# A change to a kernel

A Trainium2 kernel in raw Bass. Each change is traced through the code before it is run; then its result is given, and at the end why.

## The inputs

The reference program's inputs, by name, type and shape:

~~~text
r_dense_proj: float32 [512, 128]
ids: int32 [512, 26]
tbl_0: float32 [1000, 128]
tbl_1: float32 [1000, 128]
tbl_2: float32 [1250, 128]
tbl_3: float32 [125000, 128]
tbl_4: float32 [12500, 128]
tbl_5: float32 [12500, 128]
tbl_6: float32 [1000, 128]
tbl_7: float32 [1000, 128]
tbl_8: float32 [12500, 128]
tbl_9: float32 [12500, 128]
tbl_10: float32 [12500, 128]
tbl_11: float32 [12500, 128]
tbl_12: float32 [12500, 128]
tbl_13: float32 [1250, 128]
tbl_14: float32 [12500, 128]
tbl_15: float32 [1250, 128]
tbl_16: float32 [12500, 128]
tbl_17: float32 [1250, 128]
tbl_18: float32 [1000, 128]
tbl_19: float32 [1000, 128]
tbl_20: float32 [1000, 128]
tbl_21: float32 [1000, 128]
tbl_22: float32 [1000, 128]
tbl_23: float32 [1000, 128]
tbl_24: float32 [1000, 128]
tbl_25: float32 [1000, 128]
W_top1: float32 [607, 512]
b_top1: float32 [512]
W_top2: float32 [512, 256]
b_top2: float32 [256]
W_top3: float32 [256, 1]
~~~

## The kernel

This version passes the check below.

~~~python
import concourse.bass as bass
from concourse import mybir
from contextlib import ExitStack
BATCH = 512
DIM = 128
TABLES = 26
VECS = TABLES + 1
TILE = 128
TILES = BATCH // TILE
HALF = TILE // 2
HID1 = 512
HID2 = 256
S1 = HID1 // 128
S2 = HID2 // 128
QUADS = 4
PER_QUAD = HALF // QUADS
CHUNKS = 4
LAYERS = [[(27, 23), (10, 7)],
          [(27, 0), (14, 11)],
          [(27, 4), (19, 15), (4, 0)],
          [(27, 8), (22, 19), (7, 3)]]
PICKED = 8
PICK_ROWS = 1000
PER_PART = 8
PICK_PARTS = PICK_ROWS // PER_PART
PIECE = PER_PART // 2
GATHERED = TABLES - PICKED
GROUPS = [(f, min(4, GATHERED - f)) for f in range(0, GATHERED, 4)]
NG = len(GROUPS)
WARM_UPS = 13
TURNS_AFTER = {2: [(0, 0)], 3: [(0, 1)], 4: [(0, 2), (0, 3)], 5: [(0, 4), (1, 0)], 6: [(1, 1)], 7: [(1, 2)]}
BATCHES = [(0, 256), (256, 128), (384, 128)]
def build_dlrm(nc, a, y_out):
    fp32 = mybir.dt.float32
    fp32r = mybir.dt.float32r
    fp16 = mybir.dt.float16
    bf16 = mybir.dt.bfloat16
    i32 = mybir.dt.int32
    ALU = mybir.AluOpType
    ACT = mybir.ActivationFunctionType
    ctx = ExitStack()
    with ctx:
        def sb(name, shape, dt=fp32):
            return ctx.enter_context(nc.sbuf_tensor(name, shape, dt))
        def bank(name):
            return ctx.enter_context(nc.psum_tensor(name, [128, 512], fp32))
        def sem(name):
            return ctx.enter_context(nc.semaphore(name))
        ids = sb("ids", [128, TILES, GATHERED], i32)
        rows = [sb(f"rows{i}", [128, GATHERED, DIM]) for i in range(2)]
        vecs = sb("vecs", [128, BATCH, VECS])
        dense = sb("dense", [128, BATCH])
        pairs = sb("pairs", [128, CHUNKS, BATCH])
        w1 = sb("w1", [128, CHUNKS, HID1])
        w1_dense = sb("w1_dense", [128, HID1])
        w1_dense2 = sb("w1_dense2", [128, 2, HID1])
        w2 = sb("w2", [128, S1, HID2])
        w3 = sb("w3", [128, S2])
        b1 = sb("b1", [128, S1])
        b2 = sb("b2", [128, S2])
        identity = sb("identity", [128, 128])
        h1 = sb("h1", [128, S1, 256])
        h2 = sb("h2", [128, S2, 256])
        y = sb("y", [1, BATCH])
        minus_first = sb("minus_first", [PICK_PARTS, 1])
        pick_ids = [sb(f"pick_ids{i}", [PICK_PARTS, BATCH], i32) for i in range(2)]
        offset = [sb(f"offset{i}", [PICK_PARTS, BATCH], fp16) for i in range(2)]
        table = [sb(f"table{i}", [PICK_PARTS, PER_PART, DIM]) for i in range(2)]
        table_hi = [sb(f"table_hi{i}", [PICK_PARTS, PER_PART, DIM], fp32r) for i in range(2)]
        table_lo = [sb(f"table_lo{i}", [PICK_PARTS, PER_PART, DIM], fp32r) for i in range(2)]
        distance = sb("distance", [PICK_PARTS, BATCH], fp16)
        warm = sb("warm", [1, 2])
        blank = sb("blank", [128, 512], bf16)
        one = sb("one", [PICK_PARTS, 1])
        minus_last = sb("minus_last", [PICK_PARTS, 1])
        onehot = [sb(f"onehot{i}", [PICK_PARTS, PIECE, BATCH], fp32r) for i in range(2)]
        turned = [bank(f"turned{i}") for i in range(2)]
        gram = [bank(f"gram{i}") for i in range(2)]
        shared = [bank(f"shared{i}") for i in range(2)]
        h2_sum = bank("h2_sum")
        y_sum = bank("y_sum")
        ids_in = sem("ids_in")
        first_in = sem("first_in")
        dense_in = sem("dense_in")
        w1_in = sem("w1_in")
        w1d_in = sem("w1d_in")
        w2_in = sem("w2_in")
        small_in = sem("small_in")
        pick_ids_in = [sem(f"pick_ids_in{i}") for i in range(2)]
        table_in = [sem(f"table_in{i}") for i in range(2)]
        rows_in = [[sem(f"rows_in{i}_{g}") for g in range(NG)] for i in range(2)]
        ident_zero = sem("ident_zero")
        ident_ready = sem("ident_ready")
        pairs_zero = sem("pairs_zero")
        w1_dense_ready = sem("w1_dense_ready")
        dense_placed = sem("dense_placed")
        table_hi_ready = sem("table_hi_ready")
        table_lo_ready = sem("table_lo_ready")
        offset_ready = sem("offset_ready")
        onehot_ready = sem("onehot_ready")
        distance_ready = sem("distance_ready")
        last_onehot_ready = sem("last_onehot_ready")
        warm_zero = sem("warm_zero")
        blank_zero = sem("blank_zero")
        piece_used = sem("piece_used")
        picked_placed = sem("picked_placed")
        turned_ready = sem("turned_ready")
        turned_placed = sem("turned_placed")
        gram_ready = sem("gram_ready")
        layer_act = sem("layer_act")
        layer_dve = sem("layer_dve")
        pairs_act = sem("pairs_act")
        pairs_dve = sem("pairs_dve")
        h1_sum_ready = sem("h1_sum_ready")
        h1_ready = sem("h1_ready")
        h2_sum_ready = sem("h2_sum_ready")
        h2_ready = sem("h2_ready")
        y_sum_ready = sem("y_sum_ready")
        y_ready = sem("y_ready")
        y_stored = sem("y_stored")
        block = ctx.enter_context(nc.Block())
        def load_pick_ids(eng, u):
            if u >= 2:
                eng.wait_ge(offset_ready, u - 1)
            eng.dma_start(pick_ids[u % 2][:, :], a["pick_ids"][u:u + 1, :].to_broadcast([PICK_PARTS, BATCH])
                          ).then_inc(pick_ids_in[u % 2], 16)
        def load_table(eng, u):
            if u >= 2:
                eng.wait_ge(table_hi_ready, u - 1)
                eng.wait_ge(table_lo_ready, u - 1)
            eng.dma_start(table[u % 2][:, :, :],
                          a[f"tbl_{GATHERED + u}"].rearrange("(p r) d -> p r d", r=PER_PART)
                          ).then_inc(table_in[u % 2], 16)
        @block.sync
        def _(sp):
            sp.dma_start(ids[:, :, :], a["ids"]).then_inc(ids_in, 16)
            load_table(sp, 0)
            load_pick_ids(sp, 1)
            load_table(sp, 1)
            sp.dma_start(dense[:, :], a["dense_t"]).then_inc(dense_in, 16)
            for u in range(2, PICKED):
                load_pick_ids(sp, u)
                load_table(sp, u)
            sp.dma_start(w1_dense2[:, :, :], a["w1_dense"]).then_inc(w1d_in, 16)
            sp.dma_start(w1[:, :, :], a["w1_pairs"]).then_inc(w1_in, 16)
            sp.dma_start(b1[:, :], a["b1"]).then_inc(small_in, 16)
            sp.dma_start(b2[:, :], a["b2"]).then_inc(small_in, 16)
            sp.dma_start(w3[:, :], a["w3"]).then_inc(small_in, 16)
            sp.dma_start(w2[:, :, :], a["w2"]).then_inc(w2_in, 16)
            sp.wait_ge(y_ready, len(BATCHES))
            sp.dma_start(y_out, y[:, :]).then_inc(y_stored, 16)
            sp.wait_ge(y_stored, 16)
        @block.gpsimd
        def _(pool):
            nc.gpsimd.memset(identity[:, :], 0.0).then_inc(ident_zero, 1)
            pool.wait_ge(ident_zero, 1)
            nc.gpsimd.affine_select(out=identity[:, :], in_=identity[:, :], compare_op=ALU.not_equal,
                                    fill=1.0, base=0, pattern=[[-1, 128]],
                                    channel_multiplier=1).then_inc(ident_ready, 1)
            pool.wait_ge(ids_in, 16)
            for t in range(TILES):
                for g, (f0, n) in enumerate(GROUPS):
                    if t >= 2:
                        pool.wait_ge(turned_ready, NG * (t - 2) + g + 1)
                    for f in range(f0, f0 + n):
                        pool.indirect_dma_start(
                            rows[t % 2][:, f, :], None, a[f"tbl_{f}"],
                            bass.IndirectOffsetOnAxis(ids[:, t, f:f + 1], 0)).then_inc(rows_in[t % 2][g], 16)
        @block.tensor
        def _(pe):
            def pick(u):
                if u >= 2:
                    pe.wait_ge(picked_placed, u - 1)
                for half in range(2):
                    for part in range(2):
                        if half == 0 and part == 0:
                            pe.wait_ge(table_hi_ready, u + 1)
                        if half == 0 and part == 1:
                            pe.wait_ge(table_lo_ready, u + 1)
                        side = (table_hi, table_lo)[part][u % 2]
                        for k in range(PIECE):
                            c = half * PIECE + k
                            if part == 0 and c < PER_PART - 1:
                                pe.wait_ge(onehot_ready, (PER_PART - 1) * u + c + 1)
                            elif part == 0:
                                pe.wait_ge(last_onehot_ready, u + 1)
                            last = nc.tensor.matmul(shared[u % 2][:, :], side[:, c, :], onehot[half][:, k, :],
                                                    start=c == 0 and part == 0,
                                                    stop=c == PER_PART - 1 and part == 1)
                    last.then_inc(piece_used, 1)
            def turn(t, g):
                k = t * NG + g
                f0, n = GROUPS[g]
                pe.wait_ge(rows_in[t % 2][g], 16 * n * (t // 2 + 1))
                if k >= 2:
                    pe.wait_ge(turned_placed, k - 1)
                for u in range(n):
                    last = nc.tensor.transpose(turned[k % 2][:, u * 128:(u + 1) * 128],
                                               rows[t % 2][:, f0 + u, :], identity[:, :])
                last.then_inc(turned_ready, 1)
            def products(t, half):
                if half == 0:
                    pe.wait_ge(turned_placed, NG * (t + 1))
                if t == 0 and half == 0:
                    pe.wait_ge(dense_placed, 1)
                    pe.wait_ge(picked_placed, PICKED)
                if t >= 1:
                    pe.wait_ge(pairs_act, 2 * t + half - 1)
                    pe.wait_ge(pairs_dve, 2 * t + half - 1)
                for i in range(PER_QUAD):
                    for j in range(QUADS):
                        x = vecs[:, t * TILE + half * HALF + PER_QUAD * j + i, :]
                        last = nc.tensor.matmul(gram[half][32 * j:32 * j + VECS, i * VECS:(i + 1) * VECS],
                                                x, x, start=True, stop=True)
                last.then_inc(gram_ready, 1)
            def layer1(b, slices=range(S1)):
                b0, n = BATCHES[b]
                cols = slice(b0, b0 + n)
                if b == 0:
                    pe.wait_ge(dense_in, 16)
                    pe.wait_ge(w1_in, 16)
                    pe.wait_ge(w1_dense_ready, 1)
                for s in slices:
                    if S1 * b + s >= 2:
                        pe.wait_ge(h1_ready, S1 * b + s - 1)
                    o = slice(s * 128, (s + 1) * 128)
                    out = shared[s % 2][:, (s // 2) * n:(s // 2) * n + n]
                    nc.tensor.matmul(out, w1_dense[:, o], dense[:, cols], start=True, stop=False)
                    if s == 0:
                        pe.wait_ge(pairs_act, (b0 + n) // HALF)
                        pe.wait_ge(pairs_dve, (b0 + n) // HALF)
                    for c in range(CHUNKS):
                        last = nc.tensor.matmul(out, w1[:, c, o], pairs[:, c, cols],
                                                start=False, stop=c == CHUNKS - 1)
                    last.then_inc(h1_sum_ready, 1)
            def layer2(b):
                b0, n = BATCHES[b]
                if b == 0:
                    pe.wait_ge(w2_in, 16)
                else:
                    pe.wait_ge(h2_ready, b)
                for o in range(S2):
                    for s in range(S1):
                        if o == 0:
                            pe.wait_ge(h1_ready, S1 * b + s + 1)
                        last = nc.tensor.matmul(h2_sum[:, o * n:(o + 1) * n],
                                                w2[:, s, o * 128:(o + 1) * 128], h1[:, s, b0 % 256:b0 % 256 + n],
                                                start=s == 0, stop=s == S1 - 1)
                last.then_inc(h2_sum_ready, 1)
            def layer3(b):
                b0, n = BATCHES[b]
                if b == 0:
                    pe.wait_ge(small_in, 48)
                else:
                    pe.wait_ge(y_ready, b)
                pe.wait_ge(h2_ready, b + 1)
                for o in range(S2):
                    last = nc.tensor.matmul(y_sum[0:1, 0:n], w3[:, o:o + 1], h2[:, o, b0 % 256:b0 % 256 + n],
                                            start=o == 0, stop=o == S2 - 1)
                last.then_inc(y_sum_ready, 1)
            pe.wait_ge(blank_zero, 1)
            for _ in range(WARM_UPS):
                nc.tensor.matmul(y_sum[:, :], blank[:, 0:128], blank[:, :], start=True, stop=True)
            for u in range(PICKED):
                pick(u)
                if u == 0:
                    pe.wait_ge(ident_ready, 1)
                for t, g in TURNS_AFTER.get(u, []):
                    turn(t, g)
            products(0, 0)
            turn(1, 3)
            products(0, 1)
            turn(1, 4)
            products(1, 0)
            products(1, 1)
            turn(2, 0)
            turn(2, 1)
            layer1(0, [0, 1])
            turn(2, 2)
            turn(2, 3)
            layer1(0, [2, 3])
            turn(2, 4)
            layer2(0)
            products(2, 0)
            turn(3, 0)
            turn(3, 1)
            products(2, 1)
            turn(3, 2)
            turn(3, 3)
            layer3(0)
            layer1(1, [0, 1])
            turn(3, 4)
            products(3, 0)
            products(3, 1)
            layer1(1, [2, 3])
            layer1(2, [0, 1])
            layer2(1)
            layer1(2, [2, 3])
            layer3(1)
            layer2(2)
            layer3(2)
        def place_pairs(eng, copy, h, js, layer_sem):
            def put(layer, q):
                rows_n, first = LAYERS[q][layer]
                for j in js:
                    src = gram[h % 2][32 * j:32 * j + rows_n, 0:PER_QUAD * VECS]
                    b0 = h * HALF + PER_QUAD * j
                    last = copy(pairs[32 * q:32 * q + rows_n, :, b0:b0 + PER_QUAD],
                                src.rearrange("n (i m) -> n m i", m=VECS)[:, first:first + CHUNKS, :])
                return last
            for q in range(QUADS):
                last = put(0, q)
            last.then_inc(layer_sem, 1)
            eng.wait_ge(layer_sem, 2 * h + 1)
            put(1, 2)
            put(1, 3).then_inc(layer_sem, 1)
            put(1, 0)
            put(1, 1)
            eng.wait_ge(layer_sem, 2 * h + 2)
            put(2, 2)
            return put(2, 3)
        @block.scalar
        def _(act):
            def place_turned(t, g):
                k = t * NG + g
                f0, n = GROUPS[g]
                act.wait_ge(turned_ready, k + 1)
                nc.scalar.copy(vecs[:, t * TILE:(t + 1) * TILE, 1 + f0:1 + f0 + n].rearrange("d b n -> d n b"),
                               turned[k % 2][:, 0:n * 128].rearrange("d (n b) -> d n b", n=n)
                               ).then_inc(turned_placed, 1)
            def find_offset(u):
                act.wait_ge(pick_ids_in[u % 2], 16 * (u // 2 + 1))
                if u >= 2:
                    act.wait_ge(onehot_ready, (PER_PART - 1) * (u - 1))
                nc.scalar.activation(offset[u % 2][:, :], pick_ids[u % 2][:, :], ACT.Identity,
                                     bias=minus_first[:, 0:1]).then_inc(offset_ready, 1)
            def last_chunk(u):
                if u == 0:
                    act.wait_ge(offset_ready, 1)
                else:
                    act.wait_ge(offset_ready, u + 1)
                    act.wait_ge(piece_used, 2 * u)
                    act.wait_ge(last_onehot_ready, u)
                nc.scalar.activation(distance[:, :], offset[u % 2][:, :], ACT.Abs, bias=minus_last[:, 0:1]
                                     ).then_inc(distance_ready, 1)
                act.wait_ge(distance_ready, u + 1)
                nc.scalar.activation(onehot[1][:, PIECE - 1, :], distance[:, :], ACT.Relu, bias=one[:, 0:1], scale=-1.0
                                     ).then_inc(last_onehot_ready, 1)
            def split_table(u):
                act.wait_ge(table_in[u % 2], 16 * (u // 2 + 1))
                if u >= 2:
                    act.wait_ge(piece_used, 2 * (u - 1))
                nc.scalar.copy(table_hi[u % 2][:, :, :], table[u % 2][:, :, :]).then_inc(table_hi_ready, 1)
            def place_picked(u):
                act.wait_ge(piece_used, 2 * (u + 1))
                nc.scalar.copy(vecs[:, :, 1 + GATHERED + u], shared[u % 2][:, :]).then_inc(picked_placed, 1)
            def act_pairs(h):
                act.wait_ge(gram_ready, h + 1)
                place_pairs(act, nc.scalar.copy, h, (0, 2), layer_act).then_inc(pairs_act, 1)
            def relu1(b, slices=range(S1)):
                b0, n = BATCHES[b]
                for s in slices:
                    act.wait_ge(h1_sum_ready, S1 * b + s + 1)
                    nc.scalar.activation(h1[:, s, b0 % 256:b0 % 256 + n], shared[s % 2][:, (s // 2) * n:(s // 2) * n + n],
                                         ACT.Relu, bias=b1[:, s:s + 1]).then_inc(h1_ready, 1)
            load_pick_ids(act, 0)
            act.dma_start(minus_first[:, :], a["minus_first"]).then_inc(first_in, 16)
            act.wait_ge(warm_zero, 3)
            nc.scalar.activation(warm[:, 1:2], warm[:, 0:1], ACT.Relu)
            split_table(0)
            last_chunk(0)
            act.wait_ge(first_in, 16)
            find_offset(1)
            split_table(1)
            act.wait_ge(dense_in, 16)
            nc.scalar.copy(vecs[:, :, 0], dense[:, :]).then_inc(dense_placed, 1)
            find_offset(2)
            for u in range(PICKED):
                if 1 <= u and u + 2 < PICKED:
                    find_offset(u + 2)
                place_picked(u)
                if u + 1 < PICKED:
                    last_chunk(u + 1)
                if u + 2 < PICKED:
                    split_table(u + 2)
                for t, g in TURNS_AFTER.get(u, []):
                    place_turned(t, g)
            act.wait_ge(pairs_zero, 1)
            act_pairs(0)
            place_turned(1, 3)
            place_turned(1, 4)
            act_pairs(1)
            act_pairs(2)
            act_pairs(3)
            place_turned(2, 0)
            place_turned(2, 1)
            act.wait_ge(small_in, 48)
            relu1(0, [0, 1])
            place_turned(2, 2)
            place_turned(2, 3)
            relu1(0, [2, 3])
            place_turned(2, 4)
            act_pairs(4)
            place_turned(3, 0)
            place_turned(3, 1)
            act_pairs(5)
            place_turned(3, 2)
            place_turned(3, 3)
            relu1(1, [0, 1])
            place_turned(3, 4)
            act_pairs(6)
            act_pairs(7)
            relu1(1, [2, 3])
            relu1(2)
        @block.vector
        def _(dve):
            def relu2(b):
                b0, n = BATCHES[b]
                dve.wait_ge(h2_sum_ready, b + 1)
                for o in range(S2):
                    last = nc.vector.tensor_scalar(h2[:, o, b0 % 256:b0 % 256 + n], h2_sum[:, o * n:(o + 1) * n],
                                                   b2[:, o:o + 1], 0.0, ALU.add, ALU.max)
                last.then_inc(h2_ready, 1)
            def place_y(b):
                b0, n = BATCHES[b]
                dve.wait_ge(y_sum_ready, b + 1)
                nc.vector.tensor_copy(y[:, b0:b0 + n], y_sum[0:1, 0:n]).then_inc(y_ready, 1)
            def dve_pairs(h):
                dve.wait_ge(gram_ready, h + 1)
                place_pairs(dve, nc.vector.tensor_copy, h, (1, 3), layer_dve).then_inc(pairs_dve, 1)
            def compare(u, half):
                if u >= 1:
                    dve.wait_ge(piece_used, 2 * (u - 1) + half + 1)
                for k in range(PIECE - half):
                    nc.vector.tensor_scalar(onehot[half][:, k, :], offset[u % 2][:, :], float(half * PIECE + k),
                                            None, ALU.is_equal).then_inc(onehot_ready, 1)
            nc.vector.memset(blank[:, :], 0.0).then_inc(blank_zero, 1)
            nc.vector.memset(warm[:, :], 0.0).then_inc(warm_zero, 1)
            nc.vector.memset(one[:, :], 1.0).then_inc(warm_zero, 1)
            nc.vector.memset(minus_last[:, :], 1.0 - PER_PART).then_inc(warm_zero, 1)
            nc.vector.memset(pairs[:, :, :], 0.0).then_inc(pairs_zero, 1)
            dve.wait_ge(pick_ids_in[0], 16)
            dve.wait_ge(first_in, 16)
            nc.vector.tensor_scalar(offset[0][:, :], pick_ids[0][:, :], minus_first[:, 0:1], None,
                                    ALU.add).then_inc(offset_ready, 1)
            for u in range(PICKED):
                dve.wait_ge(offset_ready, u + 1)
                compare(u, 0)
                dve.wait_ge(table_hi_ready, u + 1)
                if u >= 2:
                    dve.wait_ge(piece_used, 2 * (u - 1))
                nc.vector.tensor_tensor(table_lo[u % 2][:, :, :], table[u % 2][:, :, :],
                                        table_hi[u % 2][:, :, :].bitcast(fp32), ALU.subtract).then_inc(table_lo_ready, 1)
                compare(u, 1)
            dve.wait_ge(w1d_in, 16)
            nc.vector.tensor_tensor(w1_dense[:, :], w1_dense2[:, 0, :], w1_dense2[:, 1, :],
                                    ALU.add).then_inc(w1_dense_ready, 1)
            dve.wait_ge(pairs_zero, 1)
            for h in range(4):
                dve_pairs(h)
            dve.wait_ge(small_in, 48)
            relu2(0)
            dve_pairs(4)
            dve_pairs(5)
            place_y(0)
            dve_pairs(6)
            dve_pairs(7)
            relu2(1)
            place_y(1)
            relu2(2)
            place_y(2)
def kernel(**inputs):
    import numpy as _np
    import concourse.bacc as _bacc
    from concourse import mybir as _mybir
    from concourse.bass_utils import run_bass_kernel_spmd as _run
    x = {k: _np.asarray(v) for k, v in inputs.items()}
    W1 = x["W_top1"]
    row_of = {}
    for n in range(VECS):
        for m in range(n + 1, VECS):
            row_of[n, m] = DIM + len(row_of)
    n_pairs = len(row_of)
    w1_pairs = _np.zeros((128, CHUNKS, HID1), W1.dtype)
    for q in range(QUADS):
        for c in range(CHUNKS):
            for n in range(VECS):
                m = [first for rows_n, first in LAYERS[q] if n < rows_n][-1] + c
                k = row_of.pop((min(n, m), max(n, m)), None)
                if k is not None:
                    w1_pairs[32 * q + n, c] = W1[k]
    assert not row_of
    ids = x["ids"]
    arrays = {
        "ids": ids[:, :GATHERED].reshape(TILES, 128, GATHERED).transpose(1, 0, 2),
        "pick_ids": ids[:, GATHERED:].T,
        "minus_first": -PER_PART * _np.arange(PICK_PARTS, dtype=_np.float32)[:, None],
        "dense_t": x["r_dense_proj"].T,
        "w1_dense": _np.stack([W1[:DIM], W1[DIM + n_pairs:]], axis=1),
        "w1_pairs": w1_pairs,
        "w2": x["W_top2"].reshape(S1, 128, HID2).transpose(1, 0, 2),
        "w3": x["W_top3"].reshape(S2, 128).T,
        "b1": x["b_top1"].reshape(S1, 128).T,
        "b2": x["b_top2"].reshape(S2, 128).T,
    }
    for f in range(TABLES):
        arrays[f"tbl_{f}"] = x[f"tbl_{f}"]
    nc = _bacc.Bacc("TRN2", target_bir_lowering=False, num_devices=1)
    arrays = {k: _np.ascontiguousarray(v) for k, v in arrays.items()}
    aps = {k: nc.dram_tensor(f"in_{k}", v.shape, _mybir.dt.from_np(v.dtype), kind="ExternalInput").ap()
           for k, v in arrays.items()}
    y_out = nc.dram_tensor("out_y", (BATCH, 1), _mybir.dt.float32, kind="ExternalOutput").ap()
    build_dlrm(nc, aps, y_out.rearrange("b o -> o b"))
    r = _run(nc, [{f"in_{k}": v for k, v in arrays.items()}], core_ids=[0])
    return r.results[0]["out_y"]
~~~

## The check

Each version is built for the chip and then run in the instruction-level simulator with its race detector on. The run must end, and the outputs must be finite and agree with the reference within bounds. A version can fail by a data race, a semaphore race, a deadlock, NaN or inf, wrong values, a read of memory that it has not written, or a refusal by the build. The simulator fills memory that was never written with NaN and refuses most reads of bytes that still belong to an earlier tile.

## Change 1, to the kernel above

~~~diff
--- before.py
+++ after.py
@@ -29,7 +29,10 @@
 NG = len(GROUPS)
 WARM_UPS = 13
 TURNS_AFTER = {2: [(0, 0)], 3: [(0, 1)], 4: [(0, 2), (0, 3)], 5: [(0, 4), (1, 0)], 6: [(1, 1)], 7: [(1, 2)]}
+PASSES = [(0, 256), (256, 128), (384, 64), (448, 64)]
 BATCHES = [(0, 256), (256, 128), (384, 128)]
+LAST_PASS = [max(p for p, (p0, _) in enumerate(PASSES) if p0 < b0 + n) for b0, n in BATCHES]
+H_COLS = 256
 def build_dlrm(nc, a, y_out):
     fp32 = mybir.dt.float32
     fp32r = mybir.dt.float32r
@@ -59,8 +62,8 @@
         b1 = sb("b1", [128, S1])
         b2 = sb("b2", [128, S2])
         identity = sb("identity", [128, 128])
-        h1 = sb("h1", [128, S1, 256])
-        h2 = sb("h2", [128, S2, 256])
+        h1 = sb("h1", [128, S1, H_COLS])
+        h2 = sb("h2", [128, S2, H_COLS])
         y = sb("y", [1, BATCH])
         minus_first = sb("minus_first", [PICK_PARTS, 1])
         pick_ids = [sb(f"pick_ids{i}", [PICK_PARTS, BATCH], i32) for i in range(2)]
@@ -77,8 +80,8 @@
         turned = [bank(f"turned{i}") for i in range(2)]
         gram = [bank(f"gram{i}") for i in range(2)]
         shared = [bank(f"shared{i}") for i in range(2)]
-        h2_sum = bank("h2_sum")
-        y_sum = bank("y_sum")
+        h2_sum = [bank(f"h2_sum{i}") for i in range(S2)]
+        y_sum = h2_sum[1][0:1, H_COLS:2 * H_COLS]
         ids_in = sem("ids_in")
         first_in = sem("first_in")
         dense_in = sem("dense_in")
@@ -213,16 +216,16 @@
                         last = nc.tensor.matmul(gram[half][32 * j:32 * j + VECS, i * VECS:(i + 1) * VECS],
                                                 x, x, start=True, stop=True)
                 last.then_inc(gram_ready, 1)
-            def layer1(b, slices=range(S1)):
-                b0, n = BATCHES[b]
+            def layer1(p, slices=range(S1)):
+                b0, n = PASSES[p]
                 cols = slice(b0, b0 + n)
-                if b == 0:
+                if p == 0:
                     pe.wait_ge(dense_in, 16)
                     pe.wait_ge(w1_in, 16)
                     pe.wait_ge(w1_dense_ready, 1)
                 for s in slices:
-                    if S1 * b + s >= 2:
-                        pe.wait_ge(h1_ready, S1 * b + s - 1)
+                    if S1 * p + s >= 2:
+                        pe.wait_ge(h1_ready, S1 * p + s - 1)
                     o = slice(s * 128, (s + 1) * 128)
                     out = shared[s % 2][:, (s // 2) * n:(s // 2) * n + n]
                     nc.tensor.matmul(out, w1_dense[:, o], dense[:, cols], start=True, stop=False)
@@ -238,29 +241,28 @@
                 if b == 0:
                     pe.wait_ge(w2_in, 16)
                 else:
-                    pe.wait_ge(h2_ready, b)
+                    pe.wait_ge(h2_ready, S2 * b)
+                    pe.wait_ge(y_ready, b)
                 for o in range(S2):
                     for s in range(S1):
                         if o == 0:
-                            pe.wait_ge(h1_ready, S1 * b + s + 1)
-                        last = nc.tensor.matmul(h2_sum[:, o * n:(o + 1) * n],
-                                                w2[:, s, o * 128:(o + 1) * 128], h1[:, s, b0 % 256:b0 % 256 + n],
+                            pe.wait_ge(h1_ready, S1 * LAST_PASS[b] + s + 1)
+                        last = nc.tensor.matmul(h2_sum[o][:, 0:n], w2[:, s, o * 128:(o + 1) * 128],
+                                                h1[:, s, b0 % H_COLS:b0 % H_COLS + n],
                                                 start=s == 0, stop=s == S1 - 1)
-                last.then_inc(h2_sum_ready, 1)
+                    last.then_inc(h2_sum_ready, 1)
             def layer3(b):
                 b0, n = BATCHES[b]
                 if b == 0:
                     pe.wait_ge(small_in, 48)
-                else:
-                    pe.wait_ge(y_ready, b)
-                pe.wait_ge(h2_ready, b + 1)
+                pe.wait_ge(h2_ready, S2 * (b + 1))
                 for o in range(S2):
-                    last = nc.tensor.matmul(y_sum[0:1, 0:n], w3[:, o:o + 1], h2[:, o, b0 % 256:b0 % 256 + n],
+                    last = nc.tensor.matmul(y_sum[:, 0:n], w3[:, o:o + 1], h2[:, o, b0 % H_COLS:b0 % H_COLS + n],
                                             start=o == 0, stop=o == S2 - 1)
                 last.then_inc(y_sum_ready, 1)
             pe.wait_ge(blank_zero, 1)
             for _ in range(WARM_UPS):
-                nc.tensor.matmul(y_sum[:, :], blank[:, 0:128], blank[:, :], start=True, stop=True)
+                nc.tensor.matmul(h2_sum[1][:, :], blank[:, 0:128], blank[:, :], start=True, stop=True)
             for u in range(PICKED):
                 pick(u)
                 if u == 0:
@@ -272,31 +274,32 @@
             products(0, 1)
             turn(1, 4)
             products(1, 0)
+            turn(2, 0)
             products(1, 1)
-            turn(2, 0)
             turn(2, 1)
             layer1(0, [0, 1])
             turn(2, 2)
+            layer1(0, [2])
             turn(2, 3)
-            layer1(0, [2, 3])
             turn(2, 4)
+            layer1(0, [3])
+            products(2, 0)
+            products(2, 1)
             layer2(0)
-            products(2, 0)
             turn(3, 0)
             turn(3, 1)
-            products(2, 1)
-            turn(3, 2)
-            turn(3, 3)
             layer3(0)
             layer1(1, [0, 1])
+            turn(3, 2)
+            layer1(1, [2, 3])
+            layer2(1)
+            turn(3, 3)
+            layer3(1)
             turn(3, 4)
             products(3, 0)
             products(3, 1)
-            layer1(1, [2, 3])
-            layer1(2, [0, 1])
-            layer2(1)
-            layer1(2, [2, 3])
-            layer3(1)
+            layer1(2)
+            layer1(3)
             layer2(2)
             layer3(2)
         def place_pairs(eng, copy, h, js, layer_sem):
@@ -357,11 +360,12 @@
             def act_pairs(h):
                 act.wait_ge(gram_ready, h + 1)
                 place_pairs(act, nc.scalar.copy, h, (0, 2), layer_act).then_inc(pairs_act, 1)
-            def relu1(b, slices=range(S1)):
-                b0, n = BATCHES[b]
+            def relu1(p, slices=range(S1)):
+                b0, n = PASSES[p]
                 for s in slices:
-                    act.wait_ge(h1_sum_ready, S1 * b + s + 1)
-                    nc.scalar.activation(h1[:, s, b0 % 256:b0 % 256 + n], shared[s % 2][:, (s // 2) * n:(s // 2) * n + n],
+                    act.wait_ge(h1_sum_ready, S1 * p + s + 1)
+                    nc.scalar.activation(h1[:, s, b0 % H_COLS:b0 % H_COLS + n],
+                                         shared[s % 2][:, (s // 2) * n:(s // 2) * n + n],
                                          ACT.Relu, bias=b1[:, s:s + 1]).then_inc(h1_ready, 1)
             load_pick_ids(act, 0)
             act.dma_start(minus_first[:, :], a["minus_first"]).then_inc(first_in, 16)
@@ -391,40 +395,41 @@
             place_turned(1, 4)
             act_pairs(1)
             act_pairs(2)
+            place_turned(2, 0)
             act_pairs(3)
-            place_turned(2, 0)
             place_turned(2, 1)
             act.wait_ge(small_in, 48)
             relu1(0, [0, 1])
             place_turned(2, 2)
+            relu1(0, [2])
             place_turned(2, 3)
-            relu1(0, [2, 3])
             place_turned(2, 4)
+            relu1(0, [3])
             act_pairs(4)
+            act_pairs(5)
             place_turned(3, 0)
             place_turned(3, 1)
-            act_pairs(5)
+            relu1(1, [0, 1])
             place_turned(3, 2)
+            relu1(1, [2, 3])
             place_turned(3, 3)
-            relu1(1, [0, 1])
             place_turned(3, 4)
             act_pairs(6)
             act_pairs(7)
-            relu1(1, [2, 3])
             relu1(2)
+            relu1(3)
         @block.vector
         def _(dve):
-            def relu2(b):
+            def relu2(b, parts=range(S2)):
                 b0, n = BATCHES[b]
-                dve.wait_ge(h2_sum_ready, b + 1)
-                for o in range(S2):
-                    last = nc.vector.tensor_scalar(h2[:, o, b0 % 256:b0 % 256 + n], h2_sum[:, o * n:(o + 1) * n],
-                                                   b2[:, o:o + 1], 0.0, ALU.add, ALU.max)
-                last.then_inc(h2_ready, 1)
+                for o in parts:
+                    dve.wait_ge(h2_sum_ready, S2 * b + o + 1)
+                    nc.vector.tensor_scalar(h2[:, o, b0 % H_COLS:b0 % H_COLS + n], h2_sum[o][:, 0:n],
+                                            b2[:, o:o + 1], 0.0, ALU.add, ALU.max).then_inc(h2_ready, 1)
             def place_y(b):
                 b0, n = BATCHES[b]
                 dve.wait_ge(y_sum_ready, b + 1)
-                nc.vector.tensor_copy(y[:, b0:b0 + n], y_sum[0:1, 0:n]).then_inc(y_ready, 1)
+                nc.vector.tensor_copy(y[:, b0:b0 + n], y_sum[:, 0:n]).then_inc(y_ready, 1)
             def dve_pairs(h):
                 dve.wait_ge(gram_ready, h + 1)
                 place_pairs(dve, nc.vector.tensor_copy, h, (1, 3), layer_dve).then_inc(pairs_dve, 1)
@@ -456,17 +461,15 @@
             nc.vector.tensor_tensor(w1_dense[:, :], w1_dense2[:, 0, :], w1_dense2[:, 1, :],
                                     ALU.add).then_inc(w1_dense_ready, 1)
             dve.wait_ge(pairs_zero, 1)
-            for h in range(4):
+            for h in range(6):
                 dve_pairs(h)
             dve.wait_ge(small_in, 48)
             relu2(0)
-            dve_pairs(4)
-            dve_pairs(5)
             place_y(0)
+            relu2(1)
+            place_y(1)
             dve_pairs(6)
             dve_pairs(7)
-            relu2(1)
-            place_y(1)
             relu2(2)
             place_y(2)
 def kernel(**inputs):
~~~

### Trace

1. Hunks in order.
- Constants: `PASSES` = (0,256), (256,128), (384,64), (448,64); `LAST_PASS`; `H_COLS = 256`. Shapes of `h1` and `h2` are unchanged.
- PSUM: `h2_sum` becomes two banks; `y_sum` becomes `h2_sum[1][0:1, 256:512]`.
- `layer1` and `relu1` index `PASSES`; `h1_sum_ready` and `h1_ready` now run to 16.
- `layer2`: waits `h2_ready >= 2b` and `y_ready >= b`, `h1_ready` through `LAST_PASS`, one bank and one `h2_sum_ready` increment per `o`.
- `layer3`: drops the `y_ready` wait, waits `h2_ready >= 2(b+1)`.
- Warm-ups write `h2_sum[1]`.
- PE, ACT and DVE orders are rearranged; `relu2` waits and increments per `o`; `place_y` reads the new `y_sum`.

2. Space and operands. Banks: turned 2, gram 2, shared 2, h2_sum 2, which is 8 of 8. `y_sum[:, 0:n]` with n ≤ 256 covers fp32 columns 256..511 of partition 0, inside one bank. `LAST_PASS`: ends 256, 384, 512 give [0, 1, 3]. Dtypes and engines of the operands are unchanged.

3. `shared` in `layer1`. Number the slices k = 4p+s; the bank is s%2 = k%2. `pe.wait_ge(h1_ready, S1 * p + s - 1)` means relus 0..k-2 are complete, and relu k-2 was the last reader of that bank. k=2 waits 1, k=8 waits 7, k=15 waits 14. `h1_ready` comes from ACT alone, in order k=0..15, and PE issues the slices in the same order. Output columns are 0:256 or 256:512 for p=0, and 0:64 or 64:128 for p=3. `relu1` uses the same expression. Each slice opens with `start=True` and closes before the next slice in its bank. Pair waits are (b0+n)//64 = 4, 6, 7, 8, which cover exactly the columns read.

4. Can `relu1` overwrite `h1` while `layer2` still reads it? Pass 1 writes columns 0:128, which `layer2(0)` reads. `relu1(1)` waits `h1_sum_ready >= 5`, raised by a matmul of `layer1(1,[0,1])`, issued after `layer2(0)`. The Trainium skill, PSUM — Partial Sum Buffer, states that matmuls start and complete in program order, so `layer2(0)` is complete by then. Pass 2 writes 384%256 = 128:192 and pass 3 writes 192:256. `layer2(0)` last read those, and `layer2(1)` reads only 0:128. `layer2(2)` reads 128:256 and waits `h1_ready` 13, 14, 15, 16 for s=0..3. Those values include pass 2's relus (9..12), so every column has its writer first.

5. Banks `h2_sum[0]` and `h2_sum[1]`. `h2_sum_ready` runs 1,2 / 3,4 / 5,6, and `relu2` waits 2b+o+1. While DVE reads bank 0 for o=0, PE writes bank 1, so there is no collision. DVE reads bank 1 only after 2b+2. For b ≥ 1, `pe.wait_ge(h2_ready, S2 * b)` (2, then 4) puts both earlier `relu2` reads before the new writes.
Does sharing bank 1 with `y_sum` collide? `layer3(b)` writes it after `h2_ready >= 2(b+1)`, so the `relu2` read of bank 1 is done. `place_y(b)` reads it after `y_sum_ready >= b+1`. The next PE write to bank 1 is in `layer2(b+1)`, behind `pe.wait_ge(y_ready, b)` with that layer's own b (1, then 2). That wait precedes `layer3` of the same b on PE, so it replaces the wait dropped there.

6. Written-bits in bank 1. The same page warns that two groups open at once in one bank and quadrant break each other. The order is warm-ups, the `layer2(0)` o=1 group (start at s=0, stop at s=3), the `layer3(0)` group, the `layer2(1)` group, and so on. No two overlap in PE order, and each opens with `start`. The start of `layer3` clears bits only, after `relu2` has read the data.

7. `h2` reuse. `relu2(1)` writes columns 0:128 after `h2_sum_ready >= 3`, raised in `layer2(1)`, which follows `layer3(0)` on PE. `relu2(2)` writes 128:256 after value 5, later than `layer3(0)`; `layer3(1)` reads 0:128 only. `b2` is behind `dve.wait_ge(small_in, 48)`, and `b1` behind the ACT wait placed before `relu1(0, [0, 1])`.

8. Progress, first half. Turn index k = 5t+g, and a turn waits `turned_placed >= k-1`.
- `turn(2,0)`, k=10: needs 9; ACT places (1,3) and (1,4) before `act_pairs(1)`. Its gather needs `turned_ready >= 1`.
- `products(1,0)` needs placed 10 and pairs 1. `products(1,1)` needs pairs 2, from `act_pairs(1)` and `dve_pairs(1)`, which need gram 2.
- ACT runs `act_pairs(2)` (gram 3), `place_turned(2,0)` (turned 11), `act_pairs(3)` (gram 4), `place_turned(2,1)` (12), the order in which PE produces them.
- `layer1(0,[0,1])` needs pairs 4, met on both engines. `turn(2,2)` needs 11.
- `layer1(0,[2])` needs h1 1; `relu1(0,[0,1])` follows place (2,1).
- `turn(2,3)` needs 12. `turn(2,4)` needs 13, and `place_turned(2,2)` follows relus 0 and 1.
- `layer1(0,[3])` needs h1 2.
- `products(2,0)` needs placed 15 and pairs 3; ACT runs relu 2, place (2,3), place (2,4), all fed by earlier PE work. `products(2,1)` needs pairs 4.
No wait here points forward in PE's stream.

9. Progress, second half.
- `layer2(0)` needs h1 4, from `relu1(0,[3])`.
- `turn(3,0)` needs 14 and `turn(3,1)` needs 15. The t=3 gathers need `turned_ready` 6..10, long met.
- `layer3(0)` needs h2 2. DVE runs `dve_pairs(0..5)` (gram 6, produced before `layer2(0)`), then `relu2(0)`.
- `layer1(1,[0,1])` needs h1 3, 4 and pairs 6.
- `turn(3,2)`, k=17, needs 16, from place (3,0) after `act_pairs(5)`.
- `layer1(1,[2,3])` needs h1 5, 6, from `relu1(1,[0,1])` after place (3,1).
- `layer2(1)` needs h2 2, y 1 and h1 5..8. ACT reaches `relu1(1,[2,3])` after place (3,2), whose turn is already issued.
- `turn(3,3)` needs 17. `layer3(1)` needs h2 4; `relu2(1)` follows `place_y(0)`. `turn(3,4)` needs 18.
- `products(3,0)` needs placed 20 and pairs 5; `products(3,1)` needs pairs 6.
- `layer1(2)` needs h1 7..10 and pairs 7. ACT reaches `relu1(2)` after `act_pairs(7)` (gram 8, produced). DVE reaches `dve_pairs(6)` after `place_y(1)`, fed by `layer3(1)`.
- `layer1(3)` needs h1 11..14 and pairs 8.
- `layer2(2)` needs h2 4, y 2, h1 16; `layer3(2)` needs 6. `y_ready` ends at 3 for SP.
Every wait is met by an earlier event.

10. `gram`, `turned` and semaphores. `products(t,half)` keeps its wait 2t+half-1 on both pair semaphores, which covers h-2, the last reader of that bank. ACT's turn order is still k ascending, and `act_pairs` and `dve_pairs` run h ascending, as the `layer_sem` counts 2h+1 and 2h+2 require. Each changed semaphore has one incrementing engine, so each waited value names one instruction.

11. Weighing. No step led to a failure. The riskiest new access is bank `h2_sum[1]`, shared by the o=1 sums and `y_sum`. It is closed by `pe.wait_ge(y_ready, b)` in `layer2` and `pe.wait_ge(h2_ready, S2 * (b + 1))` in `layer3`. A small doubt remains over a race report on that bank. The forecast is that the version passes.

Verdict before the run: it passes the check (chance of passing: 90 in 100).

### Result

The version passed the check.

## Why change 1 passed

A near version failed with a data race:

~~~text
PsumBankConflict: PSUM bank conflict (core 0): Activation READ(h2_sum) and the earlier DVE READ(h2_sum) both use PSUM bank 6, partitions 0-31, and nothing orders them: the earlier instruction is DVE instruction #238 and engine Activation is only synchronized with DVE instructions through #237.
[cut]
~~~

From that version to this one:

~~~diff
--- before.py
+++ after.py
@@ -81,6 +81,6 @@
         gram = [bank(f"gram{i}") for i in range(2)]
         shared = [bank(f"shared{i}") for i in range(2)]
-        h2_sum = bank("h2_sum")
-        y_sum = bank("y_sum")
+        h2_sum = [bank(f"h2_sum{i}") for i in range(S2)]
+        y_sum = h2_sum[1][0:1, H_COLS:2 * H_COLS]
         ids_in = sem("ids_in")
         first_in = sem("first_in")
@@ -243,26 +243,25 @@
                 else:
                     pe.wait_ge(h2_ready, S2 * b)
+                    pe.wait_ge(y_ready, b)
                 for o in range(S2):
                     for s in range(S1):
                         if o == 0:
                             pe.wait_ge(h1_ready, S1 * LAST_PASS[b] + s + 1)
-                        last = nc.tensor.matmul(h2_sum[:, o * n:(o + 1) * n],
-                                                w2[:, s, o * 128:(o + 1) * 128], h1[:, s, b0 % H_COLS:b0 % H_COLS + n],
+                        last = nc.tensor.matmul(h2_sum[o][:, 0:n], w2[:, s, o * 128:(o + 1) * 128],
+                                                h1[:, s, b0 % H_COLS:b0 % H_COLS + n],
                                                 start=s == 0, stop=s == S1 - 1)
-                last.then_inc(h2_sum_ready, 1)
+                    last.then_inc(h2_sum_ready, 1)
             def layer3(b):
                 b0, n = BATCHES[b]
                 if b == 0:
                     pe.wait_ge(small_in, 48)
-                else:
-                    pe.wait_ge(y_ready, b)
                 pe.wait_ge(h2_ready, S2 * (b + 1))
                 for o in range(S2):
-                    last = nc.tensor.matmul(y_sum[0:1, 0:n], w3[:, o:o + 1], h2[:, o, b0 % H_COLS:b0 % H_COLS + n],
+                    last = nc.tensor.matmul(y_sum[:, 0:n], w3[:, o:o + 1], h2[:, o, b0 % H_COLS:b0 % H_COLS + n],
                                             start=o == 0, stop=o == S2 - 1)
                 last.then_inc(y_sum_ready, 1)
             pe.wait_ge(blank_zero, 1)
             for _ in range(WARM_UPS):
-                nc.tensor.matmul(y_sum[:, :], blank[:, 0:128], blank[:, :], start=True, stop=True)
+                nc.tensor.matmul(h2_sum[1][:, :], blank[:, 0:128], blank[:, :], start=True, stop=True)
             for u in range(PICKED):
                 pick(u)
@@ -420,20 +419,16 @@
             relu1(2)
             relu1(3)
-            act.wait_ge(h2_sum_ready, len(BATCHES))
-            b0, n = BATCHES[-1]
-            nc.scalar.activation(h2[:, 1, b0 % H_COLS:b0 % H_COLS + n], h2_sum[:, n:2 * n], ACT.Relu,
-                                 bias=b2[:, 1:2]).then_inc(h2_ready, 1)
         @block.vector
         def _(dve):
             def relu2(b, parts=range(S2)):
                 b0, n = BATCHES[b]
-                dve.wait_ge(h2_sum_ready, b + 1)
                 for o in parts:
-                    nc.vector.tensor_scalar(h2[:, o, b0 % H_COLS:b0 % H_COLS + n], h2_sum[:, o * n:(o + 1) * n],
+                    dve.wait_ge(h2_sum_ready, S2 * b + o + 1)
+                    nc.vector.tensor_scalar(h2[:, o, b0 % H_COLS:b0 % H_COLS + n], h2_sum[o][:, 0:n],
                                             b2[:, o:o + 1], 0.0, ALU.add, ALU.max).then_inc(h2_ready, 1)
             def place_y(b):
                 b0, n = BATCHES[b]
                 dve.wait_ge(y_sum_ready, b + 1)
-                nc.vector.tensor_copy(y[:, b0:b0 + n], y_sum[0:1, 0:n]).then_inc(y_ready, 1)
+                nc.vector.tensor_copy(y[:, b0:b0 + n], y_sum[:, 0:n]).then_inc(y_ready, 1)
             def dve_pairs(h):
                 dve.wait_ge(gram_ready, h + 1)
@@ -476,5 +471,5 @@
             dve_pairs(6)
             dve_pairs(7)
-            relu2(2, [0])
+            relu2(2)
             place_y(2)
 def kernel(**inputs):
~~~

The change holds because every PSUM bank and quadrant it touches has one engine on it at a time. The Trainium skill, PSUM — Partial Sum Buffer, gives the rule: two engines on one bank and quadrant collide, read against read and disjoint columns included. The message agrees.

The weakest place is `h2_sum[1]`, which holds both the o=1 sums and `y_sum`. `pe.wait_ge(h2_ready, S2 * (b + 1))` (2, 4, 6) puts the DVE read in `relu2` before the `layer3` write. `pe.wait_ge(y_ready, b)` in `layer2` (1, 2) puts the `place_y` read before the next `layer2` write. Dropping either wait was not run.

The near version shows a different breach of the same rule. It kept one `h2_sum` bank and split the last batch between engines: `relu2(2, [0])` on DVE and an ACT activation on `h2_sum[:, n:2 * n]`. The ACT read waited only on `h2_sum_ready`, a PE semaphore, so nothing ordered it after the DVE read. The message reports an Activation read and DVE read #238 in bank 6; #238 is likely that `relu2(2, [0])` instruction. This version removes the ACT block and calls `relu2(2)`, so DVE is the only reader of both banks, as it was of `h2_sum` in the original kernel. Behaviour on a chip was not run.

The trace in hindsight. Step 5 decided it, with the two waits on `h2_sum[1]`; steps 8 and 9 excluded a deadlock. The pass settles the doubt of step 11 about a race report on that bank, for the simulator's detector. The trace did not state that DVE is the sole reader of both `h2_sum` banks, which is the property the near version lacked. No step rested on left-out lines or a guess.

To carry over. When a change splits, merges or shares PSUM banks, list every engine that reads or writes each bank and quadrant and find the wait between each consecutive pair of different engines there, counting two readers of disjoint columns as a pair.
